# A change to a kernel

A Trainium2 kernel in raw Bass. Each change is traced through the code before it is run; then its result is given, and at the end why.

## The inputs

From the reference program:

~~~python
kernel_name = 'mk_gnn_resnorm_d2_gnn_r16_554ca6'
~~~

The reference program's inputs, by name, type and shape:

~~~text
x: float32 [6250, 256]
src: int32 [100000]
dst: int32 [100000]
edge_type_3: int32 [100000]
node_type_4: int32 [6250]
L0_gnn_W: float32 [256, 256]
L1_gnn_W_Q: float32 [3, 4, 8, 32, 32]
L1_gnn_W_K: float32 [3, 4, 8, 32, 32]
L1_gnn_W_V: float32 [3, 4, 8, 32, 32]
L1_gnn_W_E: float32 [3, 3, 8, 32, 32]
L1_gnn_mu: float32 [3, 8, 3]
L1_gnn_Wo: float32 [3, 256, 256]
L1_gnn_bo: float32 [3, 256]
L1_gnn_ln1_g: float32 [3, 256]
L1_gnn_ln1_b: float32 [3, 256]
L1_gnn_ln2_g: float32 [3, 256]
L1_gnn_ln2_b: float32 [3, 256]
L1_gnn_w1: float32 [3, 256, 1024]
L1_gnn_b1: float32 [3, 1024]
L1_gnn_w2: float32 [3, 1024, 256]
L1_gnn_b2: float32 [3, 256]
L1_gnn_out_g: float32 [256]
L1_gnn_out_b: float32 [256]
~~~

## The kernel

This version passes the check below. Parts that the changes do not touch are left out, as marked.

~~~python
import concourse.bass as bass
from concourse import mybir
from contextlib import ExitStack
F32 = mybir.dt.float32
I32 = mybir.dt.int32
BF16 = mybir.dt.bfloat16
U8 = mybir.dt.uint8
ALU = mybir.AluOpType
ACT = mybir.ActivationFunctionType
AX = mybir.AxisListType
PE_ENGINE = mybir.EngineType.PE
DVE_ENGINE = mybir.EngineType.DVE
ACT_ENGINE = mybir.EngineType.Activation
P = 128
N, E, D = 6250, 100000, 256
# ... lines 16 to 23 left out
TILES = 16
DUOS = TILES // 2
NT = 832
BLOCKS = NT // TILES
PAIRS = NT // 2
RING = 16
TURNS = PAIRS // RING
ROUNDS = BLOCKS // 2
TRIO = [k % 3 for k in range(RING - 1)] + [1]
TRIO_BACK = [next(d for d in range(1, RING) if TRIO[k - d] == TRIO[k]) for k in range(RING)]
assert E // P + WINDOWS <= NT and N <= TYPE_STEP and NPAD < NOWHERE and NT % (2 * TILES) == 0 and TURNS % 2 == 0 and ROUNDS == TURNS
CHUNKS = -(-(NT + 1) // P)
GROUP = 2 * P
BIG = 3.0e38
FLOOR = -1.0e9
EPS = 1e-5
SOFT_EPS = 1e-10
UHEAD = HD + 1
UROW = HEADS * UHEAD
SLOT = D + UROW
ROWS = WINDOWS + 2
FIRST_ROW, ZERO_ROW, UNREAD_ROW = ROWS, ROWS + 2, ROWS + 3
SUM_BANK, SUM_BANKS = 4, 4
MARKS = CHUNKS * P // TILES
LOT = 8
LOT_DUOS = LOT // 2
WORDS = 3 * LOT
LOTS = 2 * 55
GCN_WORDS = 2 * LOT
GCN_LOTS = 2 * 54
PROJ = 2 + EDGE_TYPES
REC_PEN, REC_FIRST, REC_LAST, REC_CROSS = 0, 129, 257, 385
CROSS = 2 * TILES + 1
REC_CARRY = REC_CROSS + 2 * CROSS
REC = REC_CARRY + 1
def need(eng, sem, value):
    if isinstance(value, int) and value <= 0:
        return
    eng.wait_ge(sem, value)
# ... lines 63 to 65 left out
    eng.wait_ge(sem, value)
    eng.nop(nofuse=True)
def end_phase(nc, sems):
    engines = (nc.sync, nc.scalar, nc.vector, nc.tensor)
    for k, s in enumerate(sems):
        engines[k % len(engines)].sem_clear(s)
    nc.all_engine_barrier()
IN_RANGE = "windows are clamped to 0..WINDOWS-1 where the words are computed"
def load_words(nc, row, engine, start, tops):
    _, words = nc.values_load_multi_w_load_instructions(
        row[0:1, bass.ds(start, len(tops))], [engine], skip_runtime_bounds_check_because=IN_RANGE)
    return [nc.s_assert_within(w, 0, top, skip_runtime_bounds_check_because=IN_RANGE) for w, top in zip(words, tops)]
SUM_TOP = (SUM_BANK + SUM_BANKS - 1) * 512
ROW_TOP = UNREAD_ROW * UROW
EVAC_TOPS = [SUM_TOP] * LOT + [ROW_TOP] * LOT
PE_TOPS = [ROW_TOP] * LOT + [SUM_TOP] * 2 * LOT
RSQRT_SIGNALS = 11
SEED = 0x5F3759DF
def reciprocal_sqrt(v, value, root, bits, half, done, count):
    at = [count]
    def then(inst):
        at[0] += 1
        inst.then_inc(done, 1)
        v.wait_ge(done, at[0])
    then(v.tensor_single_scalar(bits, value.bitcast(I32), 1, ALU.arith_shift_right))
    then(v.tensor_scalar(root.bitcast(I32), bits, -1.0, float(SEED), ALU.mult, ALU.add))
    for _ in range(3):
        then(v.tensor_tensor(half, value, root, ALU.mult))
        then(v.scalar_tensor_tensor(out=half, in0=half, scalar=-0.5, in1=root, op0=ALU.mult, op1=ALU.mult))
        then(v.scalar_tensor_tensor(out=root, in0=half, scalar=1.5, in1=root, op0=ALU.add, op1=ALU.mult))
class Shared:
    pass
def constants(nc, g):
    with ExitStack() as ctx:
# ... lines 100 to 105 left out
        cleared = ctx.enter_context(nc.semaphore("const_cleared"))
# ... lines 107 to 109 left out
        with nc.Block() as block:
# ... lines 111 to 138 left out
            def _(v):
# ... lines 140 to 147 left out
                v.tensor_single_scalar(g.same_head[:], diff[:], 0, ALU.is_equal).then_inc(masks, 1)
# ... lines 149 to 154 left out
                for k in range(NODE_TYPES):
                    v.tensor_scalar(g.type_hot[:, :, k], type_col[:], float(k), None, ALU.is_equal)
        end_phase(nc, [made, masks, cleared, loaded, turned])
def index_tiles(nc, g):
    with ExitStack() as ctx:
# ... lines 160 to 169 left out
        HIST = 2 * TILES
# ... lines 171 to 193 left out
        wrow = sb("ix_wrow", [P, CHUNKS * P])
# ... lines 195 to 202 left out
        place = sb("ix_place", [P, CHUNKS, P])
# ... lines 204 to 206 left out
        hot = sb("ix_hot", [P, 2, P, HIST], BF16)
# ... lines 208 to 212 left out
        row_int = low_bits[:].rearrange("p c e -> p (c e)")
        stretch, past = (listed[:].rearrange("p c e -> p (c e)")[:, k * lists:(k + 1) * lists] for k in range(2))
        where = free[:, 0:2 * lists].rearrange("p (k t) -> p k t", k=2)
        marks = free[:, 2 * lists:2 * lists + 9 * MARKS].rearrange("p (m b) -> p m b", m=9)
        bank_row = raw[:].rearrange("p a c e -> p a (c e)").bitcast(F32)
        row_tmp = deg_cols
# ... lines 219 to 235 left out
        ps = g.ps
# ... lines 237 to 242 left out
        with nc.Block() as block:
# ... lines 244 to 288 left out
            def _(t):
# ... lines 290 to 299 left out
                for c in range(CHUNKS):
                    t.wait_ge(place_ready, c + 1)
                    tr = t.transpose(ps[:, 2 + c // 4, (c % 4) * P:(c % 4 + 1) * P], place[:, c, :], g.ident[:])
                    if c in (3, CHUNKS - 1):
                        tr.then_inc(place_turned, 1)
                def histogram(r, b):
                    t.wait_ge(hot_made, r + 1)
                    need(t, degs_copied, r - 1)
                    for u in range(HIST):
                        mm = t.matmul(ps[:, (1, 6)[b], u:u + 1], hot[:, b, :, u], ones_b[:, 0:1], start=True, stop=True)
# ... lines 310 to 327 left out
                for rows, bank in ((src_f, 6), (kv_f, 2)):
                    for c in range(CHUNKS):
                        tr = t.transpose(ps[:, bank + c // 4, (c % 4) * P:(c % 4 + 1) * P], rows[:, c, :], g.ident[:])
                    tr.then_inc(idx_turned, 1)
            @block.scalar
            def _(act):
# ... lines 334 to 346 left out
                for k, (idx, bank) in enumerate(((g.idx_x, 6), (g.idx_kv, 2))):
                    act.wait_ge(idx_turned, k + 1)
                    act.copy(idx[:, 0:512], ps[:, bank, :])
                    act.copy(idx[:, 512:NT], ps[:, bank + 1, 0:NT - 512])
            @block.vector
            def _(v):
                steps = [0]
                def then(inst):
                    steps[0] += 1
                    inst.then_inc(vec, 1)
                    v.wait_ge(vec, steps[0])
# ... lines 358 to 362 left out
                v.memset(g.gcn_tab[:], 0)
                v.memset(deg_cols[:], 0.0)
                v.tensor_scalar(g.minus_iota[:], g.iota[:], -1.0, None, ALU.mult)
                v.tensor_scalar(minus_nodes[:], g.iota[:, :, None].to_broadcast([P, P, HIST]), -1.0, None, ALU.mult).then_inc(nodes_ready, 1)
# ... lines 367 to 370 left out
                v.tensor_tensor(low[:], sample_f[:, :, None].to_broadcast(shape), limit_row[:, None, :].to_broadcast(shape),
                                ALU.is_lt).then_inc(low_ready, 1)
                v.tensor_single_scalar(low_bits[:], raw[:, 0], P - 1, ALU.bitwise_and)
                v.wait_ge(loaded_rest, 96)
                then(v.scalar_tensor_tensor(out=pack[:], in0=raw[:, 2], scalar=float(TYPE_STEP), in1=raw[:, 1], op0=ALU.mult, op1=ALU.add))
                v.scalar_tensor_tensor(out=pack[:], in0=pack[:], scalar=float(P), in1=low_bits[:], op0=ALU.mult, op1=ALU.add).then_inc(packed, 1)
# ... lines 377 to 381 left out
                then(v.tensor_scalar(probed_low[:], probed_f[:], limit_col[:], None, ALU.is_lt))
                then(v.tensor_reduce(count_col[:], probed_low[:], AX.X, ALU.add))
                then(v.scalar_tensor_tensor(out=end_col[:], in0=first[:], scalar=float(P), in1=count_col[:], op0=ALU.mult, op1=ALU.add))
# ... lines 385 to 391 left out
                then(v.tensor_scalar(ints[:], work[:, COUNT], float(P - 1), None, ALU.add))
# ... lines 393 to 396 left out
                v.scalar_tensor_tensor(out=work[:, OFF], in0=work[:, TST], scalar=-float(P), in1=work[:, START], op0=ALU.mult, op1=ALU.add)
                then(v.tensor_tensor(mask[:], work[:, TEND, None, :].to_broadcast(shape),
                                     tile_iota[:, :, None].to_broadcast(shape), ALU.is_le))
                PAST, WIN, AT, BASE, WIN_P, BEYOND, WIN_NEXT, LIVE = range(8)
                then(v.tensor_reduce(tv[:, PAST], mask[:], AX.X, ALU.add))
                then(v.tensor_scalar(tv[:, WIN], tv[:, PAST], float(WINDOWS - 1), None, ALU.min))
                then(v.tensor_tensor(window_hot[:], g.iota[:, None, 0:WINDOWS].to_broadcast(shape),
                                     tv[:, WIN, :, None].to_broadcast(shape), ALU.is_equal))
                then(v.tensor_tensor(mask[:], window_hot[:], work[:, OFF, None, :].to_broadcast(shape), ALU.mult))
                then(v.tensor_reduce(tv[:, AT], mask[:], AX.X, ALU.add))
                then(v.scalar_tensor_tensor(out=tv[:, BASE], in0=tile_iota[:], scalar=float(P), in1=tv[:, AT], op0=ALU.mult, op1=ALU.add))
                then(v.tensor_scalar(base[:], tv[:, BASE], float(E), None, ALU.min))
# ... lines 409 to 411 left out
                then(v.tensor_tensor(mask[:], window_hot[:], work[:, END, None, :].to_broadcast(shape), ALU.mult))
                then(v.tensor_reduce(tv[:, PAST], mask[:], AX.X, ALU.add))
                then(v.tensor_tensor(tv[:, LIVE], tv[:, PAST], base[:], ALU.subtract))
                v.tensor_scalar(tv[:, WIN_P], tv[:, WIN], float(P), None, ALU.mult)
                then(v.tensor_scalar(tv[:, BEYOND], tile_iota[:], float(NT), None, ALU.is_ge))
# ... lines 417 to 420 left out
                for c in range(CHUNKS):
                    v.tensor_scalar(spare[:, c, :], g.iota[:], tv[:, LIVE, c:c + 1], float(4 * P), ALU.is_ge, ALU.mult)
                v.wait_ge(listed_in, 16 * CHUNKS)
                for k, shift in enumerate(SHIFTS):
                    width = P + shift - 1
                    then(v.copy_predicated(listed[:, :, 0:width], shift_bits[:, k, :, None].to_broadcast([P, CHUNKS, width]),
# ... lines 427 to 429 left out
                for c in range(CHUNKS):
                    v.tensor_tensor(place[:, c, :], low_bits[:, c, :], spare[:, c, :], ALU.add).then_inc(place_ready, 1)
                v.wait_ge(wrow_spread, 1)
                v.tensor_copy(wrow[:], ps[:, 4:6, :].rearrange("p b c -> p (b c)")[:, 0:lists]).then_inc(wrow_copied, 1)
                v.wait_ge(wrow_copied, 1)
                def hots(r, b):
                    need(v, hot_used, r - 1)
                    tiles = minus_place_b[:, bass.ds(HIST * r, HIST)]
                    v.tensor_tensor(hot[:, b], tiles[:, None, :].to_broadcast([P, P, HIST]), minus_nodes[:],
                                    ALU.is_equal).then_inc(hot_made, 1)
# ... lines 440 to 453 left out
                v.tensor_scalar(valid[:], place[:], float(P), None, ALU.is_lt)
# ... lines 455 to 458 left out
                v.scalar_tensor_tensor(out=kv_f[:], in0=type_i[:], scalar=float(FILLED * P), in1=src_f[:], op0=ALU.mult,
# ... lines 460 to 466 left out
                v.scalar_tensor_tensor(out=g.dis[:], in0=work[:, DEG], scalar=0.0, in1=work[:, ROOT],
                                       op0=ALU.is_gt, op1=ALU.mult).then_inc(scales_ready, 1)
                v.wait_ge(scales_ready, 1)
                v.wait_ge(x_in, 16 * (-(-whole // (2 * CHUNK)) + 1))
                for k in range(0, WINDOWS // CHUNK, 2):
                    rows = x_rows[:, k * CHUNK:(k + 1) * CHUNK, :]
                    v.tensor_tensor(rows, rows, g.dis[:, k * CHUNK:(k + 1) * CHUNK, None].to_broadcast([P, CHUNK, D]),
                                    ALU.mult).then_inc(scaled, 1)
                then(v.tensor_tensor(spare[:], place[:], tv[:, WIN_P, :, None].to_broadcast([P, CHUNKS, P]), ALU.add))
                then(v.scalar_tensor_tensor(out=key_row[:], in0=spare[:], scalar=1.0, in1=valid[:], op0=ALU.add, op1=ALU.mult))
                v.tensor_scalar(key_row[:], key_row[:], -1.0, None, ALU.add).then_inc(key_row_ready, 1)
                v.memset(g.before[:, 0:1], 1.0)
                v.tensor_scalar(g.before[:, 1:BLOCKS], wrow[:, TILES - 1:NT - 1:TILES], -float(P), 1.0, ALU.mult, ALU.add)
                OWN, NEXT, LAST = range(3)
                def banks(of):
                    then(v.tensor_scalar(row_int, of, float(P // SUM_BANKS), None, ALU.mult))
                    then(v.tensor_single_scalar(row_int, row_int, 7, ALU.arith_shift_right))
                    then(v.scalar_tensor_tensor(out=bank_row[:, OWN], in0=row_int, scalar=-float(SUM_BANKS), in1=of,
                                                op0=ALU.mult, op1=ALU.add))
                    then(v.tensor_scalar(row_tmp[:], bank_row[:, OWN], float(SUM_BANKS - 1), None, ALU.is_lt))
                    then(v.scalar_tensor_tensor(out=bank_row[:, NEXT], in0=bank_row[:, OWN], scalar=1.0, in1=row_tmp[:],
                                                op0=ALU.add, op1=ALU.mult))
                    then(v.tensor_scalar(row_tmp[:], bank_row[:, OWN], 0.0, None, ALU.is_equal))
                    then(v.scalar_tensor_tensor(out=bank_row[:, LAST], in0=row_tmp[:], scalar=float(SUM_BANKS),
                                                in1=bank_row[:, OWN], op0=ALU.mult, op1=ALU.add))
                    then(v.tensor_scalar(bank_row[:, LAST], bank_row[:, LAST], -1.0, None, ALU.add))
                def table(tab, lots, words_each, part, word, lag, row, factor, offset):
                    words = tab[part:part + 1, 0:lots * words_each].rearrange("p (b c) -> p b c", c=words_each)
                    skip, turn = divmod(lag, LOT)
                    count = min(lots - skip - (turn > 0), (NT + LOT) // LOT)
                    whole_row = row[part:part + 1, 0:NT + LOT].rearrange("p (b u) -> p b u", u=LOT)
                    v.tensor_scalar(words[:, skip:skip + count, word + turn:word + LOT], whole_row[:, 0:count, 0:LOT - turn],
                                    float(factor), float(offset), ALU.mult, ALU.add)
                    if turn:
                        v.tensor_scalar(words[:, skip + 1:skip + 1 + count, word:word + turn],
                                        whole_row[:, 0:count, LOT - turn:LOT], float(factor), float(offset), ALU.mult, ALU.add)
                START_W, END_W, GOES_ON, MORE_THAN, WAS_FIRST, FIRST_OF, FIRST_BEFORE, TO_FIRST, TO_NEXT = range(9)
                by_block = wrow[:].rearrange("p (b u) -> p b u", u=TILES)
                v.memset(marks[:, END_W, 0:1], -1.0)
                v.memset(marks[:, FIRST_OF, 0:MARKS:2], float(FIRST_ROW))
                v.memset(marks[:, FIRST_OF, 1:MARKS:2], float(FIRST_ROW + 1))
                v.memset(marks[:, FIRST_BEFORE, 0:MARKS:2], float(FIRST_ROW + 1))
                v.memset(marks[:, FIRST_BEFORE, 1:MARKS:2], float(FIRST_ROW))
# ... lines 510 to 513 left out
                v.tensor_tensor(marks[:, WAS_FIRST, 1:MARKS], marks[:, END_W, 1:MARKS], marks[:, START_W, 0:MARKS - 1], ALU.is_equal)
                then(v.tensor_tensor(marks[:, GOES_ON], marks[:, START_W], marks[:, END_W], ALU.is_equal))
# ... lines 516 to 524 left out
                def spread(mark):
                    return marks[:, mark, :, None].to_broadcast([P, MARKS, TILES])
                def blocks_of(row):
                    return row.rearrange("p (b u) -> p b u", u=TILES)
                v.tensor_tensor(blocks_of(stretch), by_block, spread(MORE_THAN), ALU.add)
                then(v.tensor_tensor(blocks_of(past), by_block, spread(START_W), ALU.subtract))
                v.scalar_tensor_tensor(out=blocks_of(where[:, 0]), in0=blocks_of(past), scalar=0.0, in1=spread(TO_FIRST),
                                       op0=ALU.is_equal, op1=ALU.mult)
                then(v.scalar_tensor_tensor(out=blocks_of(where[:, 1]), in0=blocks_of(past), scalar=1.0, in1=spread(TO_NEXT),
                                            op0=ALU.is_equal, op1=ALU.mult))
                then(v.tensor_tensor(where[:, 0], where[:, 0], where[:, 1], ALU.add))
                then(v.tensor_tensor(where[:, 0], where[:, 0], wrow[:], ALU.add))
                then(v.tensor_tensor(past[:, 1:lists], stretch[:, 1:lists], stretch[:, 0:lists - 1], ALU.not_equal))
                then(v.scalar_tensor_tensor(out=where[:, 0], in0=where[:, 0], scalar=-float(UNREAD_ROW), in1=past,
                                            op0=ALU.add, op1=ALU.mult))
                then(v.tensor_scalar(marks[:, START_W], marks[:, START_W], 1.0, None, ALU.add))
                then(v.scalar_tensor_tensor(out=marks[:, END_W], in0=marks[:, START_W], scalar=-float(ZERO_ROW),
                                            in1=marks[:, GOES_ON], op0=ALU.add, op1=ALU.mult))
                pairs = g.tab[0:1, 0:2 * BLOCKS].rearrange("p (b c) -> p b c", c=2)
                v.tensor_scalar(pairs[:, :, 0], marks[0:1, START_W, 0:BLOCKS], float(UROW), None, ALU.mult)
                v.tensor_scalar(pairs[:, :, 1], marks[0:1, END_W, 0:BLOCKS], float(ZERO_ROW), float(UROW), ALU.add, ALU.mult)
                first_bank = SUM_BANK * 512
                own, following, previous = bank_row[:, OWN], bank_row[:, NEXT], bank_row[:, LAST]
                banks(wrow[:])
                table(g.gcn_tab, GCN_LOTS, GCN_WORDS, 32, 0, 0, own, 512, first_bank)
                table(g.gcn_tab, GCN_LOTS, GCN_WORDS, 32, LOT, 0, following, 512, first_bank)
                table(g.gcn_tab, GCN_LOTS, GCN_WORDS, 64, 0, GCN_EVAC, previous, 512, first_bank)
                table(g.gcn_tab, GCN_LOTS, GCN_WORDS, 64, LOT, GCN_EVAC, wrow, UROW, 0)
                then(v.memset(row_tmp[:], 0.0))
                banks(stretch)
                table(g.tab, LOTS, WORDS, 32, 0, 2 * LAG_Q, wrow, UROW, 2 * UROW)
                table(g.tab, LOTS, WORDS, 32, LOT, 2 * LAG_SUM, own, 512, first_bank)
                table(g.tab, LOTS, WORDS, 32, 2 * LOT, 2 * LAG_SUM, following, 512, first_bank)
                table(g.tab, LOTS, WORDS, 64, 0, LAG_EVAC, previous, 512, first_bank)
                table(g.tab, LOTS, WORDS, 64, LOT, LAG_EVAC, where[:, 0], UROW, UNREAD_ROW * UROW)
        end_phase(nc, sems)
def gather_tiles(nc, pool, idx, stage, staged, used, fetch):
    def turn(i, half):
        r = 2 * i + half
        first = isinstance(r, int) and r == 0
        nc.gpsimd.tensor_copy(stage[:, half, :], idx[:, bass.ds(2 * RING * r, 2 * RING)]).then_inc(staged, 1)
        need_apart(pool, staged, r + 1)
        for k in range(RING):
            if not first:
# ... lines 569 to 577 left out
GCN_EVAC = 3
def gcn_edges(nc, g):
    with ExitStack() as ctx:
# ... lines 581 to 589 left out
        hot = sb("gc_hot", [P, RING, 2, P])
        hot8 = sb("gc_hot8", [P, 2, DUOS, GROUP], U8)
        hot_t8 = sb("gc_hot_t8", [P, 2, DUOS, GROUP], U8)
        place = sb("gc_place", [P, 2 * TILES])
        staged, placed, hot_ready, summed, evacuated, cleared = (
# ... lines 595 to 609 left out
        flat = g.ps[:].rearrange("p b c -> p (b c)")
        with nc.Block() as block:
            @block.sync
            def _(sp):
                def load_keys(i):
                    for b in range(2):
                        tiles = g.key_d[bass.ds(2 * TILES * i + TILES * b, TILES), :]
                        sp.dma_start(kt[:, b, :], tiles[:, None, :].to_broadcast([TILES, HEADS, P])).then_inc(keys_in[b], 16)
# ... lines 618 to 648 left out
            @block.scalar
            def _(act):
                def evacuate(n, j, words, w):
                    source, dest = flat[:, bass.ds(words[w], D)], g.sums[:, bass.ds(words[LOT + w], D)]
                    act.lower_ap(source)
                    act.lower_ap(dest)
                    need(act, summed, n + j)
                    need_apart(act, evacuated, 2 * n + j)
                    act.copy(dest, source).then_inc(evacuated, 1)
                def turn(i, last=False):
                    for k in range(2 if last else RING):
                        n, w = RING * i + k, 2 * (k % LOT_DUOS)
                        if k % LOT_DUOS == 0:
                            words = load_words(nc, g.gcn_tab[64:65], ACT_ENGINE,
                                               4 * GCN_WORDS * i + (k // LOT_DUOS) * GCN_WORDS, EVAC_TOPS)
                        if not isinstance(n, int) or n >= 2:
                            evacuate(n - 2, 1, words, w)
                        if not last:
                            b, u = divmod(k, DUOS)
                            act.wait_ge(hot_ready, n + 1)
                            if u == 0:
                                need(act, hot8_stored[b], 16 * i)
                            act.copy(hot8[:, b, u, :], hot[:, k].rearrange("p j n -> p (j n)")).then_inc(hot8_made, 1)
                        if not isinstance(n, int) or n >= 1:
                            evacuate(n - 1, 0, words, w + 1)
                act.wait_ge(cleared, 1)
                turn(0)
                with act.Fori(1, TURNS) as i:
                    turn(i)
                turn(TURNS, last=True)
            @block.tensor
            def _(t):
                def clear(bank):
                    return t.matmul(bank, g.zeros_b[:, 0:P], g.zeros_b[:, 0:D], start=True, stop=True, skip_group_check=True)
                def turn(i):
                    for k in range(RING):
                        n = RING * i + k
                        if k % LOT_DUOS == 0:
                            words = load_words(nc, g.gcn_tab[32:33], PE_ENGINE,
                                               4 * GCN_WORDS * i + (k // LOT_DUOS) * GCN_WORDS, [SUM_TOP] * 2 * LOT)
                        at = [flat[:, bass.ds(words[2 * (k % LOT_DUOS) + j], D)] for j in range(2)]
                        after = [flat[:, bass.ds(words[LOT + 2 * (k % LOT_DUOS) + j], D)] for j in range(2)]
                        for ap in at + after:
                            t.lower_ap(ap)
                        t.wait_ge(hot_ready, n + 1)
                        need(t, hot_t8_made, n - TRIO_BACK[k] + 1)
                        for j in range(2):
                            t.transpose(g.ps[:, TRIO[k], j * P:(j + 1) * P], hot[:, k, j, :], g.ident[:])
                        t.wait_ge(g.landed[k], 32 * i + 32)
                        for j in range(2):
                            mm = t.matmul(at[j], hot[:, k, j, :], rows[:, (2 * k + j) * D:(2 * k + j + 1) * D],
                                          start=False, stop=True, skip_group_check=True)
                            if j == 1:
                                mm.then_inc(summed, 1)
                            need(t, evacuated, 2 * n + j + 3 - SUM_BANKS)
                            clear(after[j])
                        if k == AT_CROSS:
                            t.wait_ge(ends_ready, i + 1)
                            t.matmul(g.ps[:, CROSS_BANK, 0:2 * CROSS], g.same_head[:], ends[:].rearrange("p q c -> p (q c)"),
                                     start=True, stop=True).then_inc(crossed, 1)
                for bank in range(SUM_BANKS):
                    d = clear(g.ps[:, SUM_BANK + bank, 0:D])
                d.then_inc(cleared, 1)
                turn(0)
                with t.Fori(1, TURNS) as i:
                    turn(i)
            @block.vector
            def _(v):
                v.memset(last_key[:], -2.0)
                v.memset(rec[:], -BIG).then_inc(vec, 1)
                v.wait_ge(vec, 1)
                SIGNALS = 5
                def tile_ends(i):
                    for b in range(2):
                        v.wait_ge(keys_in[b], 16 * i + 16)
                    own = g.tile_hot[:, None, :].to_broadcast([P, 2, TILES])
                    v.tensor_tensor(ends[:, :, 0:TILES], own, kt[:, :, 0:1].to_broadcast([P, 2, TILES]), ALU.mult)
                    v.tensor_tensor(ends[:, :, TILES:2 * TILES], own, kt[:, :, P - 1:P].to_broadcast([P, 2, TILES]), ALU.mult)
# ... lines 727 to 731 left out
                def record(i):
                    signals = [SIGNALS * i + 2]
                    def then(inst):
                        signals[0] = signals[0] + 1
                        inst.then_inc(vec, 1)
                        v.wait_ge(vec, signals[0])
# ... lines 738 to 740 left out
                    v.tensor_tensor(rec[:, :, REC_FIRST:REC_FIRST + P], kt[:], kt[:, :, 0:1].to_broadcast([P, 2, P]),
                                    ALU.not_equal)
                    v.tensor_tensor(rec[:, :, REC_LAST:REC_LAST + P], kt[:], kt[:, :, P - 1:P].to_broadcast([P, 2, P]),
# ... lines 744 to 746 left out
                    v.tensor_tensor(rec[:, :, REC_CROSS:REC_CROSS + CROSS], cross,
                                    kt[:, :, 0:1].to_broadcast([P, 2, CROSS]), ALU.not_equal)
                    v.tensor_tensor(rec[:, :, REC_CROSS + CROSS:REC_CARRY], cross,
                                    kt[:, :, P - 1:P].to_broadcast([P, 2, CROSS]), ALU.not_equal)
                    then(v.tensor_tensor(carry[:, 0], cross[:, :, CROSS - 1], before, ALU.add))
                    then(v.tensor_tensor(carry[:, 1], cross[:, :, CROSS - 1], kt[:, :, 0], ALU.is_equal))
                    then(v.tensor_tensor(carry[:, 0], carry[:, 0], carry[:, 1], ALU.mult))
                    v.tensor_scalar(rec[:, :, REC_CARRY], carry[:, 0], -1.0, None, ALU.add)
                    then(v.tensor_scalar(rec[:, :, REC_PEN + 1:REC_PEN + P], rec[:, :, REC_PEN + 1:REC_PEN + P], -BIG,
                                         None, ALU.mult))
                    v.tensor_scalar(rec[:, :, REC_FIRST:REC_CARRY], rec[:, :, REC_FIRST:REC_CARRY], -BIG, None,
                                    ALU.mult).then_inc(rec_ready, 1)
                def make_hot(i, k):
                    n = RING * i + k
                    if k == 0:
                        need(v, hot_ready, n)
                        v.tensor_copy(place[:], g.minus_place[:, bass.ds(2 * RING * i, 2 * RING)]).then_inc(placed, 1)
                        v.wait_ge(placed, i + 1)
                    need(v, summed, n - RING + 1)
                    need(v, hot8_made, n - RING + 1)
                    v.tensor_tensor(hot[:, k], place[:, 2 * k:2 * k + 2, None].to_broadcast([P, 2, P]),
                                    g.minus_iota[:, None, :].to_broadcast([P, 2, P]), ALU.is_equal).then_inc(hot_ready, 1)
                def copy_columns(i, k):
                    b, u = divmod(k, DUOS)
                    v.wait_ge(summed, RING * i + k + 1)
                    if u == 0:
                        need(v, hot_t8_stored[b], 16 * i)
                    v.tensor_copy(hot_t8[:, b, u, :], g.ps[:, TRIO[k], 0:GROUP]).then_inc(hot_t8_made, 1)
                def turn(i):
                    for k in range(RING):
                        make_hot(i, k)
                        if k >= LAG_COPY:
                            copy_columns(i, k - LAG_COPY)
                        elif not isinstance(i, int):
                            copy_columns(i - 1, RING + k - LAG_COPY)
                        if k == AT_ENDS:
                            tile_ends(i)
# ... lines 784 to 805 left out
def row_scales(v, s, rows, done, count):
    need_apart(v, done, count + 1)
# ... lines 808 to 810 left out
    of = slice(rows[0], rows[-1] + 1)
    v.wait_ge(done, count + 2)
    v.tensor_scalar(s.var[:, of], s.mom[:, of, 1], EPS, None, ALU.add).then_inc(done, 1)
    v.wait_ge(done, count + 3)
    reciprocal_sqrt(v, s.var[:, of], s.rstd[:, of], s.bits[:, of], s.half[:, of], done, count + 3)
# ... lines 816 to 820 left out
def both(vector):
    return vector[:, None, :].to_broadcast([P, 2, D])
# ... lines 823 to 848 left out
class MomentTiles:
    def __init__(self, sb, name, count):
        self.stat = sb(name + "_stat", [P, count, 6])
        self.mom = sb(name + "_mom", [P, count, 2])
        self.var = sb(name + "_var", [P, count])
        self.bits = sb(name + "_bits", [P, count], I32)
        self.half = sb(name + "_half", [P, count])
        self.rstd = sb(name + "_rstd", [P, 2, count])
        self.shift = sb(name + "_shift", [P, 2, count])
SCALE_SIGNALS = 3 + RSQRT_SIGNALS
def norm_scales(v, s, par, part, done, count, ready):
# ... lines 860 to 862 left out
    v.wait_ge(done, count + 1)
    v.tensor_scalar(s.var[:, part], s.mom[:, part, 1], EPS, None, ALU.add).then_inc(done, 1)
    v.wait_ge(done, count + 2)
    reciprocal_sqrt(v, s.var[:, part], s.rstd[:, par, part], s.bits[:, part], s.half[:, part], done, count + 2)
# ... lines 867 to 889 left out
        ps = g.ps
# ... lines 891 to 1034 left out
class Projection:
# ... lines 1036 to 1058 left out
    def bank(self, b, k):
        return self.g.ps[:, 2 + 3 * b + k, 0:len(self.BANK_HEADS[k]) * self.WIDTH].rearrange("p (h o e) -> p h o e", o=PROJ, e=HD)
    def load_weights(self, sp):
        g, of = self.g, bass.ds(self.layer, 1)
        for t in range(NODE_TYPES):
            sp.dma_start(self.wk[t * HD:(t + 1) * HD, :, :], g.w_k[of, t].rearrange("a h d e -> (a d) h e")).then_inc(self.k_in, 16)
        sp.dma_start(self.we[:], g.w_e[of].rearrange("a t h m e -> (a m) t h e")).then_inc(self.k_in, 16)
        sp.dma_start(self.mu[:].rearrange("p h t -> p (h t)"),
                     g.mu[of].rearrange("a h t -> a (h t)").to_broadcast([P, HEADS * EDGE_TYPES])).then_inc(self.k_in, 16)
        for t in range(NODE_TYPES):
            rows = slice(t * HD, (t + 1) * HD)
            for dram, dest in ((g.w_q, self.w[rows, :, 0, :]), (g.w_v, self.w[rows, :, 1, :])):
                sp.dma_start(dest, dram[of, t].rearrange("a h d e -> (a d) h e")).then_inc(self.w_in, 16)
    def store_all(self, sp):
        g = self.g
        def store(i, both=True):
            for b in range(2 if both else 1):
# ... lines 1076 to 1079 left out
                sp.dma_start(rows[:, :, D:SLOT],
                             self.vs[:, b].rearrange("p h e -> p (h e)")[:, None, :]
                             .to_broadcast([P, EDGE_TYPES, UROW])).then_inc(self.stored[b], 16)
# ... lines 1083 to 1106 left out
    def mix(self, t, n, b):
# ... lines 1108 to 1110 left out
        for k, heads in enumerate(self.BANK_HEADS):
            for h in heads:
                mm = t.matmul(self.bank(b, k)[:, h - heads[0]], self.xmt[:, b, h, :], self.w[:, h], start=True, stop=True)
# ... lines 1114 to 1137 left out
    def out(self, act, i, b):
# ... lines 1139 to 1141 left out
        for k, heads in enumerate(self.BANK_HEADS):
            act.copy(self.vs[:, b, heads[0]:heads[-1] + 1, 0:HD], self.bank(b, k)[:, :, 1, :]).then_inc(self.out_v, 1)
# ... lines 1144 to 1149 left out
    def mask(self, pool, i, b):
        n = 2 * i + b
        shape = [P, HEADS, NODE_TYPES, HD]
        types = self.g.type_hot[:, bass.ds(n, 1), :][:, :, :, None].to_broadcast(shape)
        need(pool, self.turned, n - 1)
        self.nc.gpsimd.tensor_tensor(self.xm[:, b],
                                     self.rows(n, b).rearrange("p (h d) -> p h d", h=HEADS)[:, :, None, :].to_broadcast(shape),
                                     types, ALU.mult).then_inc(self.masked, 1)
    def scale_weights(self, v):
        v.wait_ge(self.k_in, 16 * (NODE_TYPES + 2))
        v.tensor_scalar(self.mu[:], self.mu[:], float(HD) ** -0.5, None, ALU.mult).then_inc(self.mu_scaled, 1)
        v.wait_ge(self.w_mixed, 1)
        v.wait_ge(self.mu_scaled, 1)
        for half in range(2):
            shape = [P, 4, EDGE_TYPES, HD]
            d = v.tensor_tensor(self.w[:, 4 * half:4 * half + 4, 2:PROJ, :],
                                self.g.ps[:, self.weight_bank + half, 0:4 * EDGE_TYPES * HD].rearrange("p (h t e) -> p h t e", h=4, t=EDGE_TYPES),
                                self.mu[:, 4 * half:4 * half + 4, :, None].to_broadcast(shape), ALU.mult)
        d.then_inc(self.w_ready, 1)
    def out_rows(self, v):
        def out(i, b):
            n = 2 * i + b
            need(v, self.stored[b], 32 * i)
            for k, heads in enumerate(self.BANK_HEADS):
                q_row = self.g.sums[:, bass.ds(UROW * (n + 2) + heads[0] * HD, len(heads) * HD)]
                v.wait_ge(self.out_v, 3 * n + k + 1)
                v.tensor_copy(self.ks[:, b, :, heads[0]:heads[-1] + 1, :].rearrange("p t h e -> p h t e"),
                              self.bank(b, k)[:, :, 2:PROJ, :])
                d = v.tensor_copy(q_row.rearrange("p (h e) -> p h e", e=HD), self.bank(b, k)[:, :, 0, :])
# ... lines 1179 to 1189 left out
HRING = 4
# ... lines 1191 to 1204 left out
def attention_edges(nc, g, layer, nw):
    with ExitStack() as ctx:
# ... lines 1207 to 1217 left out
        hot = sb("at_hot", [P, HRING, 2, P])
# ... lines 1219 to 1240 left out
        (t_cast, h_cast, stepped, multiplied, scored, weighed, weighed_too, evacuated, cleared) = (
# ... lines 1242 to 1247 left out
        ps = g.ps
        flat = ps[:].rearrange("p b c -> p (b c)")
# ... lines 1250 to 1279 left out
        def block_words(part, engine, i, k, tops):
            return load_words(nc, g.tab[part:part + 1], engine, 4 * WORDS * i + (k // LOT_DUOS) * WORDS, tops)
        with nc.Block() as block:
            @block.sync
            def _(sp):
# ... lines 1285 to 1308 left out
                for k, dram in enumerate((g.bo, g.ln1_g, g.ln1_b, g.b2, g.ln2_g, g.ln2_b)):
                    sp.dma_start(nw.rows[:, k, :], dram[bass.ds(layer, 1), :].to_broadcast([P, D])).then_inc(nw.loaded, 16)
# ... lines 1311 to 1326 left out
            def _(act):
                def evacuate(n, j, words, w, first_of_block=None):
                    source, dest = flat[:, bass.ds(words[w], UROW)], g.sums[:, bass.ds(words[LOT + w], UROW)]
# ... lines 1330 to 1334 left out
                    need_apart(act, evacuated, 2 * n + j)
                    act.copy(dest, source).then_inc(evacuated, 1)
                def emit(k, at, i, words):
                    if k % LOT_DUOS == 0:
                        words[:] = block_words(64, ACT_ENGINE, i, k, EVAC_TOPS)
                    u, w = k % DUOS, 2 * (k % LOT_DUOS)
                    if now := at(LAG_EVAC // 2 + 1):
                        n, slot, turn = now
                        evacuate(n, 1, words, w)
                    if now := at(LAG_WEIGH):
                        n, slot, turn = now
                        par, place = divmod(slot, DUOS)
                        if place == 0:
                            act.wait_ge(hot_in[par], 16 * turn + 16)
                        need_summed(act, n - HRING + 1)
                        act.copy(hot[:, slot % HRING].rearrange("p j e -> p (j e)"), hot8[:, par, place, :]).then_inc(h_cast, 1)
                    if now := at(LAG_EVAC // 2):
                        n, slot, turn = now
                        evacuate(n, 0, words, w + 1, 2 * turn + slot // DUOS if slot % DUOS == 0 else None)
                    if now := at(0):
                        n, slot, turn = now
                        b = slot // DUOS
# ... lines 1357 to 1359 left out
                        act.copy(hot_t[:, slot % HRING].rearrange("p j e -> p (j e)"), hot_t8[:, b, u, :]).then_inc(t_cast, 1)
# ... lines 1361 to 1368 left out
                    if now := at(LAG_WEIGH):
                        n, slot, turn = now
                        par, place = divmod(slot, DUOS)
                        if place == 0:
                            act.wait_ge(weights_ready, 2 * turn + par + 1)
                        need_summed(act, n - WRING + 1)
                        for j in range(2):
                            d = act.activation(wv[:, slot % WRING, j, SPLIT * UHEAD:UROW], kv[:, 2 * slot + j, D + SPLIT * UHEAD:SLOT], ACT.Copy,
                                               scale=weight[:, par, 2 * place + j, SPLIT:HEADS])
# ... lines 1378 to 1383 left out
                evacuate(PAIRS, 0, words, LOT - 1)
            @block.tensor
            def _(t):
                def clear(bank):
                    return t.matmul(bank, g.zeros_b[:, 0:P], g.zeros_b[:], start=True, stop=True, skip_group_check=True)
                def emit(k, at, i, words):
                    if k % LOT_DUOS == 0:
                        words[:] = block_words(32, PE_ENGINE, i, k, PE_TOPS)
                    w = 2 * (k % LOT_DUOS)
                    if now := at(LAG_SUM):
                        n, slot, turn = now
                        own = [flat[:, bass.ds(words[LOT + w + j], UROW)] for j in range(2)]
                        following = [flat[:, bass.ds(words[2 * LOT + w + j], UROW)] for j in range(2)]
                        for ap in own + following:
# ... lines 1398 to 1401 left out
                        for j in range(2):
                            mm = t.matmul(own[j], hot[:, slot % HRING, j, :], wv[:, slot % WRING, j, :],
# ... lines 1404 to 1406 left out
                            need(t, evacuated, 2 * n + j + 3 - SUM_BANKS)
                            clear(following[j])
                    if now := at(LAG_Q):
                        n, slot, turn = now
# ... lines 1411 to 1414 left out
                        need(t, multiplied, n - TRIO_BACK[slot] + 1)
                        for j in range(2):
                            mm = t.matmul(ps[:, TRIO[slot], j * D:(j + 1) * D], hot_t[:, slot % HRING, j, :], q_rows[j],
# ... lines 1418 to 1440 left out
                for bank in range(SUM_BANKS):
                    d = clear(ps[:, SUM_BANK + bank, 0:UROW])
# ... lines 1443 to 1445 left out
            def _(v):
                def fade_sums(b, par):
                    to, before = load_words(nc, g.tab[0:1], DVE_ENGINE, 2 * b, [ROW_TOP, ROW_TOP])
# ... lines 1449 to 1453 left out
                    v.wait_ge(evacuated, TILES * (b + 1) + 1)
                    v.tensor_tensor(faded_sums[:].rearrange("p (h e) -> p h e", h=HEADS),
                                    before.rearrange("p (h e) -> p h e", h=HEADS),
                                    fade[:, par, :, None].to_broadcast([P, HEADS, UHEAD]), ALU.mult).then_inc(merging, 1)
# ... lines 1458 to 1462 left out
                def emit(k, at, i):
# ... lines 1464 to 1469 left out
                    if score_now:
                        n, slot, turn = score_now
                        v.wait_ge(stepped, n + 1)
                        v.wait_ge(g.landed[slot], landed_before + 32 * turn + 32)
                        keys = kv[:, 2 * slot:2 * slot + 2, 0:D]
                        v.tensor_tensor(prod[:, slot % 2].rearrange("p (j c) -> p j c", j=2),
                                        ps[:, TRIO[slot], :].rearrange("p (j c) -> p j c", j=2), keys,
                                        ALU.mult).then_inc(multiplied, 1)
                    if across:
# ... lines 1479 to 1482 left out
                        v.tensor_tensor(seen[:], soft(ENDS_AT, CROSS)[:, None, :].to_broadcast(shape),
                                        rec[:, par, REC_CROSS:REC_CARRY].rearrange("p (k c) -> p k c", k=2),
                                        ALU.add).then_inc(softened, 1)
                    if weigh_now:
                        n, slot, turn = weigh_now
                        par, w = divmod(slot, DUOS)
# ... lines 1489 to 1491 left out
                        v.tensor_tensor(wv[:, slot % WRING, :, 0:SPLIT * UHEAD].rearrange("p j (h e) -> p j h e", h=SPLIT),
                                        kv[:, 2 * slot:2 * slot + 2, D:D + SPLIT * UHEAD].rearrange("p j (h e) -> p j h e", h=SPLIT),
                                        weight[:, par, 2 * w:2 * w + 2, 0:SPLIT, None].to_broadcast([P, 2, SPLIT, UHEAD]),
# ... lines 1495 to 1507 left out
                    if score_now:
                        n, slot, turn = score_now
                        par, w = divmod(slot, DUOS)
# ... lines 1511 to 1513 left out
                        v.tensor_reduce(score[:, par, 2 * w:2 * w + 2, :],
                                        prod[:, slot % 2].rearrange("p (j h e) -> p j h e", j=2, h=HEADS),
# ... lines 1516 to 1532 left out
                    if maxima:
# ... lines 1534 to 1539 left out
                        v.tensor_tensor(ends[:, 0:2 * TILES].rearrange("p (k t) -> p k t", k=2),
                                        g.tile_hot[:, None, :].to_broadcast(shape),
                                        top[:, ::P - 1][:, :, None].to_broadcast(shape), ALU.mult).then_inc(ends_ready, 1)
                    if across:
                        b, par = across
                        v.wait_ge(softened, 7 * b + 7)
                        v.tensor_scalar(fall_row[:], g.iota[:], rec[:, par, REC_CARRY:REC_CARRY + 1], fall[:],
                                        ALU.is_equal, ALU.mult)
# ... lines 1548 to 1558 left out
def attention_nodes(nc, g, layer, nw, following=None):
    with ExitStack() as ctx:
# ... lines 1561 to 1598 left out
        ps = g.ps
        pj = None
        if following is not None:
            pj = Projection(nc, g, following, sb, sem, 3)
# ... lines 1603 to 1606 left out
        with nc.Block() as block:
# ... lines 1608 to 1768 left out
            def _(v):
                v.wait_ge(w_in, 16 * 10)
                def average(n, b):
# ... lines 1772 to 1777 left out
                    v.tensor_tensor(a[:, b].rearrange("p w (h e) -> p w h e", h=HEADS),
                                    sums[:, :, :, 0:HD],
                                    part[:, b, :, :, None].to_broadcast([P, 2, HEADS, HD]), ALU.mult).then_inc(averaged, 1)
# ... lines 1781 to 1814 left out
def last_norms(nc, g):
    with ExitStack() as ctx:
# ... lines 1817 to 1838 left out
        ps = g.ps
        def steps_of(k):
            return range(PER_BATCH * k, min(PER_BATCH * (k + 1), STEPS))
        with nc.Block() as block:
            @block.sync
            def _(sp):
# ... lines 1845 to 1851 left out
                sp.dma_start(rows[:, 0, :], g.out_g.rearrange("(a d) -> a d", a=1).to_broadcast([P, D])).then_inc(w_in, 16)
                sp.dma_start(rows[:, 1, :], g.out_b.rearrange("(a d) -> a d", a=1).to_broadcast([P, D])).then_inc(w_in, 16)
# ... lines 1854 to 1891 left out
            def _(v):
# ... lines 1893 to 1897 left out
                for r in range(ROUNDS_ALL):
# ... lines 1899 to 1915 left out
                    for n in steps_of(r - SUMS) if SUMS <= r < BATCHES + SUMS else ():
                        width = windows_of(n)
                        own = x[:, 2 * n:2 * n + width]
                        v.wait_ge(normed, n + 1)
                        v.tensor_tensor(own, own, rows[:, 0:1].to_broadcast([P, width, D]), ALU.mult).then_inc(gained, 1)
                        v.wait_ge(shifted, n + 1)
                        v.wait_ge(gained, n + 1)
                        v.tensor_tensor(own, own, ps[:, n % BANKS, 0:width * D].rearrange("p (w c) -> p w c", c=D),
# ... lines 1924 to 1928 left out
def gnn_kernel(nc, ins, out):
# ... lines 1930 to 1945 left out
    with ExitStack() as ctx:
        def sb(name, shape, dt=F32):
            return ctx.enter_context(nc.sbuf_tensor(name, shape, dt))
        g.ps = ctx.enter_context(nc.psum_tensor("ps", [P, 8, 512], F32))
# ... lines 1950 to 1965 left out
        with nc.sbuf_tensor("before", [P, BLOCKS], F32) as g.before, \
                nc.sbuf_tensor("minus_iota", [P, P], F32) as g.minus_iota, \
                nc.sbuf_tensor("minus_place", [P, CHUNKS * P], F32) as g.minus_place, \
                nc.sbuf_tensor("gcn_words", [P, GCN_LOTS * GCN_WORDS], I32) as g.gcn_tab, \
# ... lines 1970 to 1974 left out
        with nc.Fori(0, LAYERS - 1) as layer:
            with ExitStack() as weights:
                nw = NodeWeights(nc, weights, g.tag)
                attention_edges(nc, g, layer, nw)
                attention_nodes(nc, g, layer, nw, following=layer + 1)
# ... lines 1980 to 2000 left out
~~~

## The check

Each version is built for the chip and then run in the instruction-level simulator with its race detector on. The run must end, and the outputs must be finite and agree with the reference within bounds. A version can fail by a data race, a semaphore race, a deadlock, NaN or inf, wrong values, a read of memory that it has not written, or a refusal by the build. The simulator fills memory that was never written with NaN and refuses most reads of bytes that still belong to an earlier tile.

## Change 1, to the kernel above

~~~diff
--- before.py
+++ after.py
@@ -44,6 +44,7 @@
 ROWS = WINDOWS + 2
 FIRST_ROW, ZERO_ROW, UNREAD_ROW = ROWS, ROWS + 2, ROWS + 3
 SUM_BANK, SUM_BANKS = 4, 4
+GCN_SLOTS = 2 * SUM_BANKS
 MARKS = CHUNKS * P // TILES
 LOT = 8
 LOT_DUOS = LOT // 2
@@ -77,6 +78,8 @@
     return [nc.s_assert_within(w, 0, top, skip_runtime_bounds_check_because=IN_RANGE) for w, top in zip(words, tops)]
 SUM_TOP = (SUM_BANK + SUM_BANKS - 1) * 512
 ROW_TOP = UNREAD_ROW * UROW
+GCN_TOP = SUM_BANK * 512 + (GCN_SLOTS - 1) * D
+GCN_EVAC_TOPS = [GCN_TOP] * LOT + [ROW_TOP] * LOT
 EVAC_TOPS = [SUM_TOP] * LOT + [ROW_TOP] * LOT
 PE_TOPS = [ROW_TOP] * LOT + [SUM_TOP] * 2 * LOT
 RSQRT_SIGNALS = 11
@@ -478,16 +481,16 @@
                 v.memset(g.before[:, 0:1], 1.0)
                 v.tensor_scalar(g.before[:, 1:BLOCKS], wrow[:, TILES - 1:NT - 1:TILES], -float(P), 1.0, ALU.mult, ALU.add)
                 OWN, NEXT, LAST = range(3)
-                def banks(of):
-                    then(v.tensor_scalar(row_int, of, float(P // SUM_BANKS), None, ALU.mult))
+                def banks(of, count):
+                    then(v.tensor_scalar(row_int, of, float(P // count), None, ALU.mult))
                     then(v.tensor_single_scalar(row_int, row_int, 7, ALU.arith_shift_right))
-                    then(v.scalar_tensor_tensor(out=bank_row[:, OWN], in0=row_int, scalar=-float(SUM_BANKS), in1=of,
+                    then(v.scalar_tensor_tensor(out=bank_row[:, OWN], in0=row_int, scalar=-float(count), in1=of,
                                                 op0=ALU.mult, op1=ALU.add))
-                    then(v.tensor_scalar(row_tmp[:], bank_row[:, OWN], float(SUM_BANKS - 1), None, ALU.is_lt))
+                    then(v.tensor_scalar(row_tmp[:], bank_row[:, OWN], float(count - 1), None, ALU.is_lt))
                     then(v.scalar_tensor_tensor(out=bank_row[:, NEXT], in0=bank_row[:, OWN], scalar=1.0, in1=row_tmp[:],
                                                 op0=ALU.add, op1=ALU.mult))
                     then(v.tensor_scalar(row_tmp[:], bank_row[:, OWN], 0.0, None, ALU.is_equal))
-                    then(v.scalar_tensor_tensor(out=bank_row[:, LAST], in0=row_tmp[:], scalar=float(SUM_BANKS),
+                    then(v.scalar_tensor_tensor(out=bank_row[:, LAST], in0=row_tmp[:], scalar=float(count),
                                                 in1=bank_row[:, OWN], op0=ALU.mult, op1=ALU.add))
                     then(v.tensor_scalar(bank_row[:, LAST], bank_row[:, LAST], -1.0, None, ALU.add))
                 def table(tab, lots, words_each, part, word, lag, row, factor, offset):
@@ -545,13 +548,13 @@
                 v.tensor_scalar(pairs[:, :, 1], marks[0:1, END_W, 0:BLOCKS], float(ZERO_ROW), float(UROW), ALU.add, ALU.mult)
                 first_bank = SUM_BANK * 512
                 own, following, previous = bank_row[:, OWN], bank_row[:, NEXT], bank_row[:, LAST]
-                banks(wrow[:])
-                table(g.gcn_tab, GCN_LOTS, GCN_WORDS, 32, 0, 0, own, 512, first_bank)
-                table(g.gcn_tab, GCN_LOTS, GCN_WORDS, 32, LOT, 0, following, 512, first_bank)
-                table(g.gcn_tab, GCN_LOTS, GCN_WORDS, 64, 0, GCN_EVAC, previous, 512, first_bank)
+                banks(wrow[:], GCN_SLOTS)
+                table(g.gcn_tab, GCN_LOTS, GCN_WORDS, 32, 0, 0, own, D, first_bank)
+                table(g.gcn_tab, GCN_LOTS, GCN_WORDS, 32, LOT, 0, following, D, first_bank)
+                table(g.gcn_tab, GCN_LOTS, GCN_WORDS, 64, 0, GCN_EVAC, previous, D, first_bank)
                 table(g.gcn_tab, GCN_LOTS, GCN_WORDS, 64, LOT, GCN_EVAC, wrow, UROW, 0)
                 then(v.memset(row_tmp[:], 0.0))
-                banks(stretch)
+                banks(stretch, SUM_BANKS)
                 table(g.tab, LOTS, WORDS, 32, 0, 2 * LAG_Q, wrow, UROW, 2 * UROW)
                 table(g.tab, LOTS, WORDS, 32, LOT, 2 * LAG_SUM, own, 512, first_bank)
                 table(g.tab, LOTS, WORDS, 32, 2 * LOT, 2 * LAG_SUM, following, 512, first_bank)
@@ -660,7 +663,7 @@
                         n, w = RING * i + k, 2 * (k % LOT_DUOS)
                         if k % LOT_DUOS == 0:
                             words = load_words(nc, g.gcn_tab[64:65], ACT_ENGINE,
-                                               4 * GCN_WORDS * i + (k // LOT_DUOS) * GCN_WORDS, EVAC_TOPS)
+                                               4 * GCN_WORDS * i + (k // LOT_DUOS) * GCN_WORDS, GCN_EVAC_TOPS)
                         if not isinstance(n, int) or n >= 2:
                             evacuate(n - 2, 1, words, w)
                         if not last:
@@ -685,7 +688,7 @@
                         n = RING * i + k
                         if k % LOT_DUOS == 0:
                             words = load_words(nc, g.gcn_tab[32:33], PE_ENGINE,
-                                               4 * GCN_WORDS * i + (k // LOT_DUOS) * GCN_WORDS, [SUM_TOP] * 2 * LOT)
+                                               4 * GCN_WORDS * i + (k // LOT_DUOS) * GCN_WORDS, [GCN_TOP] * 2 * LOT)
                         at = [flat[:, bass.ds(words[2 * (k % LOT_DUOS) + j], D)] for j in range(2)]
                         after = [flat[:, bass.ds(words[LOT + 2 * (k % LOT_DUOS) + j], D)] for j in range(2)]
                         for ap in at + after:
@@ -700,14 +703,14 @@
                                           start=False, stop=True, skip_group_check=True)
                             if j == 1:
                                 mm.then_inc(summed, 1)
-                            need(t, evacuated, 2 * n + j + 3 - SUM_BANKS)
+                            need(t, evacuated, 2 * n + j + 3 - GCN_SLOTS)
                             clear(after[j])
                         if k == AT_CROSS:
                             t.wait_ge(ends_ready, i + 1)
                             t.matmul(g.ps[:, CROSS_BANK, 0:2 * CROSS], g.same_head[:], ends[:].rearrange("p q c -> p (q c)"),
                                      start=True, stop=True).then_inc(crossed, 1)
-                for bank in range(SUM_BANKS):
-                    d = clear(g.ps[:, SUM_BANK + bank, 0:D])
+                for slot in range(GCN_SLOTS):
+                    d = clear(flat[:, SUM_BANK * 512 + slot * D:SUM_BANK * 512 + (slot + 1) * D])
                 d.then_inc(cleared, 1)
                 turn(0)
                 with t.Fori(1, TURNS) as i:
~~~

### Trace

1. Hunks in order.
 - Constants: adds `GCN_SLOTS = 8`.
 - Tops: adds `GCN_TOP = 4*512 + 7*256 = 3840` and `GCN_EVAC_TOPS`.
 - `banks(of, count)`: the modulus becomes a parameter. It touches `row_int`, `bank_row` and `row_tmp`.
 - Tables: GCN words use modulus 8 and factor `D`; `banks(stretch, SUM_BANKS)` keeps 4.
 - ACT `load_words`: new tops.
 - PE `load_words`: new tops.
 - PE turn: the wait becomes `2 * n + j + 3 - GCN_SLOTS`, on `evacuated`.
 - Initial clears: eight 256-column clears over PSUM banks 4 to 7.

2. Names and arithmetic of the words. `SUM_BANK`, `D`, `LOT` and `ROW_TOP` are defined before they are used. For window 0, `row_int = 0*16 >> 7 = 0`, OWN 0, NEXT 1, LAST 0+8-1 = 7. For window 7, 112>>7 = 0, OWN 7, `is_lt 7` gives 0, NEXT 0, LAST 6. For window 8, 128>>7 = 1, OWN 0, LAST 7. The words are 2048 + 256*slot, at most 3840, and the slice ends at 4096, the width of `flat`. Bounds and operand legality close here: each output is 256 fp32 inside one 2 KiB bank.

3. Attention tables. Is the old modulus kept there? `banks(stretch, SUM_BANKS)` with factor 512 yields the former offsets, and `EVAC_TOPS` and `PE_TOPS` are untouched. Nothing changes in attention.

4. Slot to bank map. Slot s lies in bank 4 + s//2. Slots 0 and 1 share bank 4, 2 and 3 share bank 5, 4 and 5 share bank 6, 6 and 7 share bank 7. Before, each window slot owned a whole bank, with only its first 256 columns in use.

5. Wait distance for reuse of a slot. At tile T = 2n+j, PE clears the slot of window w(T)+1 after `evacuated >= T - 5`, so evacuations 0 to T-6 are done. The oldest outstanding one, T-5, reads window w(T-5)-1, which is at least w(T)-6 if windows advance by one per tile. Its distance from w(T)+1 is 7, below 8, so the same bytes are not reused. At T = 4 the value is -1 and `need` skips it; at T = 6 it is 1. The last trip has T = 831 and needs 826. ACT's evacuation for tile 2(n-1) waits `summed >= n-1`, PE's increments reach it without needing anything later, and no cycle appears. By address this holds.

6. Evacuation of the previous window's data. The evacuation of tile T reads slot w(T)-1. `evacuate(n - 1, 0, ...)` waits `need(act, summed, n + j)` with its own n, which means every accumulating matmul of pairs before it is complete. The last tile into window w(T)-1 is at or before T-1, which is covered for j = 0; for j = 1 the count n+1 covers the pair itself. The bytes read are final.

7. Same bank, different bytes: is the ACT read ordered with PE writes? Take a tile T in window 1, with a next tile T+1 also in window 1. ACT runs `act.copy(dest, source)` with source slot 0, bank 4, columns 0 to 255. PE runs `t.matmul(at[j], ...)` for T+1 into slot 1, bank 4, columns 256 to 511, on all 128 partitions. PE's waits before that matmul are `hot_ready`, `hot_t8_made`, `landed[k]`, and `evacuated` from the preceding clear, which demands only T-5. None waits for evacuation T. ACT waits for `summed` up to pair n or n+1, which places it after the accumulating matmuls of earlier pairs but not apart from later ones. The ACT read and the PE write are therefore unordered in the same bank and the same quadrants.

8. Could `hot8_made` or the ring close it? DVE's `need(v, hot8_made, n - RING + 1)` holds PE only within 16 pairs of ACT. That does not separate tile T's evacuation from tile T+1's matmul. Pair order on ACT places `evacuate(n-1, 0)` after `act.wait_ge(hot_ready, n + 1)`, and that same `hot_ready` value releases PE for pair n. So both engines are typically active together. The Trainium skill's PSUM page says a TensorE write and a ScalarE read on one bank × quadrant raise `PSUM_COLLISION` even at disjoint columns, and that guarding must be by bank, not by address.

9. Did the version before have this overlap? Previous, own and following windows were w-1, w and w+1 modulo 4, so three distinct banks. A PE lag of T-1 gave outstanding reads at w-2 at the oldest, against a clear of w+1, distance 3. Reads and writes never met in a bank. The new packing is what brings slots w-1 and w together for odd w. The relaxed wait adds another case: with several windows in flight, a clear of w+1 may share a bank with an older read.

10. Bits of the neighbour slot. `clear` uses `start=True`, and the PSUM page states that a first matmul clears the written bits over the whole 2 KiB bank in the quadrants written. Window 0, tile 0: the matmul accumulates into slot 0, then `clear(after[0])` targets slot 1, same bank 4, and slot 0's bits go to 0. Tile 1, still in window 0: `t.matmul(at[1], ..., start=False)` finds the bits clear and overwrites the partial sum. Each even-slot window with several tiles keeps only its last tile's product. E/P is about 781 tiles and N/P about 49 windows, so there are around 16 tiles per window on average.

11. Odd slots. Window 1 clears slot 2 in bank 5, so bank 4's bits stay. Slot 1 had its zeros and bits written by its own clear and accumulates correctly. Slot 0's data is left alone while awaiting evacuation. The value fault is limited to even slots, yet that is half of the graph sums.

12. Initial clears. Slot 1's clear drops slot 0's bits but leaves its zero data; the first matmul overwrites, which gives the same value. ACT's first evacuation reads slot 7, written here and ordered by `act.wait_ge(cleared, 1)`. No unwritten read results. In window 0 the evacuations read slot 7 in bank 7 while PE writes bank 4, so the conflict starts with window 1.

13. Weighing. Two faults stand. The sums of even slots are overwritten on every schedule, and they would show only when outputs are compared at the end. The unordered ACT read and PE write in one bank appear as soon as window 1 is being summed, during the run, and no semaphore orders them; a check that counts bank conflicts should stop there first. If that check went by bytes only, the result would be wrong values instead. The forecast is a failure by a PSUM bank conflict, with wrong values as the second possibility.

Verdict before the run: it fails with a data race (chance of passing: 2 in 100).

### Result

The version failed with a data race.

~~~text
PsumBankConflict: PSUM bank conflict (core 0): Activation READ(ps) and the earlier PE WRITE(ps) both use PSUM bank 4, partitions 0-31, and nothing orders them: the earlier instruction is PE instruction #1236 and engine Activation is only synchronized with PE instructions through #1235.
Prior Instruction I-3847 :  PE Matmult wait:S[gc_evacuated]>=R[PE_tmp_3844] out=[dt.float32@ps_set:R[PE_tmp_3827][[4096, 128], [1, 256]]] in=[dt.bfloat16@zeros_b_set:[[264, 128], [1, 256]], dt.bfloat16@zeros_b_set:[[264, 128], [1, 128]]] start_tensor_calc=True stop_tensor_calc=True tile_size=(128, 128) tile_position=(0, 0) 
Current Instruction I-2549 : ACT TensorCopy out=[dt.float32@sums_set:R[Activation_tmp_2542][[14784, 128], [1, 256]]] in=[dt.float32@ps_set:R[Activation_tmp_2538][[4096, 128], [1, 256]]]  update:S[gc_evacuated]++1
~~~

## Why change 1 failed

Another version passed the same check. Against the failing version (the hunks that bear on the fault; 4 others are left out):

~~~diff
--- before.py
+++ after.py
@@ -44,7 +44,6 @@
 ROWS = WINDOWS + 2
 FIRST_ROW, ZERO_ROW, UNREAD_ROW = ROWS, ROWS + 2, ROWS + 3
 SUM_BANK, SUM_BANKS = 4, 4
-GCN_SLOTS = 2 * SUM_BANKS
 MARKS = CHUNKS * P // TILES
 LOT = 8
 LOT_DUOS = LOT // 2
@@ -481,16 +478,16 @@
                 v.memset(g.before[:, 0:1], 1.0)
                 v.tensor_scalar(g.before[:, 1:BLOCKS], wrow[:, TILES - 1:NT - 1:TILES], -float(P), 1.0, ALU.mult, ALU.add)
                 OWN, NEXT, LAST = range(3)
-                def banks(of, count):
-                    then(v.tensor_scalar(row_int, of, float(P // count), None, ALU.mult))
+                def banks(of):
+                    then(v.tensor_scalar(row_int, of, float(P // SUM_BANKS), None, ALU.mult))
                     then(v.tensor_single_scalar(row_int, row_int, 7, ALU.arith_shift_right))
-                    then(v.scalar_tensor_tensor(out=bank_row[:, OWN], in0=row_int, scalar=-float(count), in1=of,
+                    then(v.scalar_tensor_tensor(out=bank_row[:, OWN], in0=row_int, scalar=-float(SUM_BANKS), in1=of,
                                                 op0=ALU.mult, op1=ALU.add))
-                    then(v.tensor_scalar(row_tmp[:], bank_row[:, OWN], float(count - 1), None, ALU.is_lt))
+                    then(v.tensor_scalar(row_tmp[:], bank_row[:, OWN], float(SUM_BANKS - 1), None, ALU.is_lt))
                     then(v.scalar_tensor_tensor(out=bank_row[:, NEXT], in0=bank_row[:, OWN], scalar=1.0, in1=row_tmp[:],
                                                 op0=ALU.add, op1=ALU.mult))
                     then(v.tensor_scalar(row_tmp[:], bank_row[:, OWN], 0.0, None, ALU.is_equal))
-                    then(v.scalar_tensor_tensor(out=bank_row[:, LAST], in0=row_tmp[:], scalar=float(count),
+                    then(v.scalar_tensor_tensor(out=bank_row[:, LAST], in0=row_tmp[:], scalar=float(SUM_BANKS),
                                                 in1=bank_row[:, OWN], op0=ALU.mult, op1=ALU.add))
                     then(v.tensor_scalar(bank_row[:, LAST], bank_row[:, LAST], -1.0, None, ALU.add))
                 def table(tab, lots, words_each, part, word, lag, row, factor, offset):
@@ -548,13 +545,13 @@
                 v.tensor_scalar(pairs[:, :, 1], marks[0:1, END_W, 0:BLOCKS], float(ZERO_ROW), float(UROW), ALU.add, ALU.mult)
                 first_bank = SUM_BANK * 512
                 own, following, previous = bank_row[:, OWN], bank_row[:, NEXT], bank_row[:, LAST]
-                banks(wrow[:], GCN_SLOTS)
-                table(g.gcn_tab, GCN_LOTS, GCN_WORDS, 32, 0, 0, own, D, first_bank)
-                table(g.gcn_tab, GCN_LOTS, GCN_WORDS, 32, LOT, 0, following, D, first_bank)
-                table(g.gcn_tab, GCN_LOTS, GCN_WORDS, 64, 0, GCN_EVAC, previous, D, first_bank)
+                banks(wrow[:])
+                table(g.gcn_tab, GCN_LOTS, GCN_WORDS, 32, 0, 0, own, 512, first_bank)
+                table(g.gcn_tab, GCN_LOTS, GCN_WORDS, 32, LOT, 0, following, 512, first_bank)
+                table(g.gcn_tab, GCN_LOTS, GCN_WORDS, 64, 0, GCN_EVAC, previous, 512, first_bank)
                 table(g.gcn_tab, GCN_LOTS, GCN_WORDS, 64, LOT, GCN_EVAC, wrow, UROW, 0)
                 then(v.memset(row_tmp[:], 0.0))
-                banks(stretch, SUM_BANKS)
+                banks(stretch)
                 table(g.tab, LOTS, WORDS, 32, 0, 2 * LAG_Q, wrow, UROW, 2 * UROW)
                 table(g.tab, LOTS, WORDS, 32, LOT, 2 * LAG_SUM, own, 512, first_bank)
                 table(g.tab, LOTS, WORDS, 32, 2 * LOT, 2 * LAG_SUM, following, 512, first_bank)
@@ -703,14 +700,14 @@
                                           start=False, stop=True, skip_group_check=True)
                             if j == 1:
                                 mm.then_inc(summed, 1)
-                            need(t, evacuated, 2 * n + j + 3 - GCN_SLOTS)
+                            need(t, evacuated, 2 * n + j + 3 - SUM_BANKS)
                             clear(after[j])
                         if k == AT_CROSS:
                             t.wait_ge(ends_ready, i + 1)
                             t.matmul(g.ps[:, CROSS_BANK, 0:2 * CROSS], g.same_head[:], ends[:].rearrange("p q c -> p (q c)"),
                                      start=True, stop=True).then_inc(crossed, 1)
-                for slot in range(GCN_SLOTS):
-                    d = clear(flat[:, SUM_BANK * 512 + slot * D:SUM_BANK * 512 + (slot + 1) * D])
+                for bank in range(SUM_BANKS):
+                    d = clear(g.ps[:, SUM_BANK + bank, 0:D])
                 d.then_inc(cleared, 1)
                 turn(0)
                 with t.Fori(1, TURNS) as i:
~~~

The change packs two window slots into each PSUM bank: `table(..., own, D, first_bank)` steps by 256 columns, so slots 0 and 1 both lie in bank 4.

`evacuate(n, 0)` waits on PE only by `need(act, summed, n + j)`, which covers PE through the j == 1 matmul of pair n-1. The next PE instruction is that tile's `clear(after[j])`. This fits the message: the PE write reads `zeros_b` and waits on `gc_evacuated`, is #1236, and ACT is synchronized through #1235.

If the window advances at tile 2n, ACT reads slot w(2n-1) and the clear writes w(2n-1)+1. For an even slot both share a bank, here bank 4, so likely slots 0 and 1. The register-held wait makes a `Fori` trip likely; the message names no trip.

The repair restores modulus `SUM_BANKS` and factor 512. The same missing wait is then harmless, because own and following are different banks. `2 * n + j + 3 - SUM_BANKS` keeps a clear at most three windows past the oldest outstanding read, short of the four at which a bank recurs. That cures the conflict.

The deciding rule is in the message and in the Trainium skill's PSUM page: guard by bank × quadrant, not address. By that page, a TensorE write beside a ScalarE read there raises `PSUM_COLLISION` even at disjoint columns when they overlap in time, and the read can return wrong data. A chip would be exposed too (not run).

The trace in hindsight. Steps 4, 7 and 9 decided it: two slots per bank, and an ACT read unordered with a PE write. Step 7 followed the matmul into slot 1 within window 1. The message names a clear, which step 9 only touched with "may share a bank with an older read". The reported clear needs no relaxed wait, only the window boundary after `summed`.

Step 10's "the matmul accumulates into slot 0" is false for tile 0: slot 1's initial clear had already dropped slot 0's bits, so it overwrites. Step 12 has that right.

Recounted and sound: the T-5 wait, distance 7, values -1, 1 and 826, old distance 3, about 16 tiles per window. The overwritten even-slot sums follow from the code and the PSUM page; not run, and absent from the passing version, where each slot has its own bank.

To carry over. When a change packs several accumulators into one PSUM bank, recheck every reader against PE writes by bank, including the clear issued just after the signalling matmul. Check too whether a `start=True` clear drops a neighbour's has_written bits in that bank.
